# A change to a kernel

A Trainium2 kernel in raw Bass. Each change is traced through the code before it is run; then its result is given, and at the end why.

## The inputs

From the reference program:

~~~python
kernel_name = 'mk_adj_ffn_d2_adj_r2_b4b8c9'
~~~

The reference program's inputs, by name, type and shape:

~~~text
x: float32 [4096, 256]
adj: float32 [4096, 4096]
L0_gnn_W: float32 [256, 256]
L0_gnn_b: float32 [256]
L0_ffn_Wg: float32 [256, 8]
L0_ffn_bg: float32 [8]
L0_ffn_W1: float32 [8, 256, 1024]
L0_ffn_b1: float32 [8, 1024]
L0_ffn_W2: float32 [8, 1024, 256]
L0_ffn_b2: float32 [8, 256]
L1_gnn_W: float32 [256, 256]
L1_gnn_b: float32 [256]
~~~

## The kernel

This version passes the check below. Parts that the changes do not touch are left out, as marked.

~~~python
import concourse.bass as bass
from concourse import mybir
P = 128
T = 4096
NT = T // P
D = 256
DC = D // P
F = 1024
FC = F // P
E = 8
G = 8
NG = NT // G
SWEEP = 1024
NS = T // SWEEP
OT = SWEEP // P
RING = 8
NJG = NT // RING
RING2 = 16
EARLY = 4
HALF_SWEEP = 512
IB = SWEEP // HALF_SWEEP
SLOT = 256
SR = SLOT // P
MAX_SLOTS = (2 * T + E * (SLOT - 1)) // SLOT
MAX_PAIRS = (MAX_SLOTS + 1) // 2
BLOCKS = 2 * MAX_PAIRS * SR
WS = 64.0
YS = 256.0
EPS = 1e-5
# ... lines 30 to 33 left out
ALU = mybir.AluOpType
ACT = mybir.ActivationFunctionType
AX = mybir.AxisListType.X
ds = bass.ds
UNITS = 2 * E * DC
W2_UNIT0 = E * DC
LATE_UNIT0 = 28
LATE_ROWS_UNIT = 24
MIDDLE_RING = 4
PSUM_HOTS = 40
MORE_PAIRS = 2 * MAX_PAIRS
ROW = D + E
HOTS = 8
FLAG = 1.875
SUM_SCALE = 0.25
SUM2_SCALE = 1.0 / 512
W0C = D + 2 + E
class Steps:
    def __init__(self, eng, sem, base=0):
        self.eng, self.sem, self.base, self.n = eng, sem, base, 0
    def did(self, ins):
        ins.then_inc(self.sem, 1)
        self.n += 1
    def wait(self):
        self.eng.wait_ge(self.sem, self.base + self.n)
    def link(self, ins):
        self.did(ins)
        self.wait()
def program(nc, x, adjT, W0, b0, Wg, bg, W1, b1t, W2, b2, WL, bL, identity, upper, out):
    ln_rows = nc.dram_tensor("ln_rows", [T + P, ROW], F32, kind="Internal").ap()
    x_rows = nc.dram_tensor("x_rows", [T + P, D], F32, kind="Internal").ap()
    end = nc.sbuf_usable_end - 32
    bottom = -(-nc.sbuf_base // 64) * 64
    X_AT = (end - NT * D * 4) // 64 * 64
    W_AT = X_AT + NT * D * 4 - UNITS * 2 * 1024 * 2
    size = {F32: 4, F16: 2, I32: 4, I16: 2}
    class Region:
        def __init__(self, at, top):
            self.at, self.top = at, top
        def __call__(self, name, shape, dt):
            n = size[dt]
            for k in shape[1:]:
                n *= k
            t = nc.alloc_sbuf_tensor_at(name, shape, dt, offset=self.at)
            self.at += -(-n // 64) * 64
            assert self.at <= self.top, (name, self.at, self.top)
            return t
# ... lines 81 to 83 left out
    before = keep("before", [P, P], F32)
# ... lines 85 to 121 left out
    WORK_AT = keep.at
# ... lines 123 to 126 left out
    AFTER_AGG = work.at
    HALF_UNIT = 512
    w1_flat = experts[:, 0:W2_UNIT0, :, :].rearrange("p u h (k f) -> p (u h k) f", f=HALF_UNIT)
    def w1_part(half, h):
        return w1_flat[:, ds(half * 2 + h, 1), :].rearrange("p a f -> p (a f)")
    stage = [Region(X_AT + 16384 + k * 4096, end)(f"stage{k}", [P, 1024], F32) for k in range(MIDDLE_RING)]
    late_stage = [Region(W_AT - 16384 + k * 4096, W_AT)(f"late_stage{k}", [P, 1024], F32) for k in range(UNITS - LATE_UNIT0)]
    LATE_AT = W_AT - 16384
    adj_early = [Region(LATE_AT + k * 4096, W_AT)(f"adj_early{k}", [P, SWEEP], F32) for k in range(EARLY)]
    W2_u = W2.rearrange("e (h f p) d -> (e h) p f d", p=P, f=FC // 2)
    pb = [nc.alloc_psum_tensor(f"bank{i}", [P, 512], F32) for i in range(8)]
    sems = {}
    def sem(name):
        if name not in sems:
            sems[name] = nc.alloc_semaphore(name)
        return sems[name]
    def tile_stats(v, st, b, row):
        st.wait()
        st.did(v.memset(carry[:, 0:1], 0.0))
        st.did(v.bn_stats(stats[:, b, :], row))
    def norm_root(a, tag, turn):
        a.wait_ge(sem(tag + "var_ready"), turn + 1)
        a.activation(std[:, :], ve[:, :], ACT.Sqrt).then_inc(sem(tag + "std_ready"), 1)
    def project(pe, dst, hi, lo, cols, w, width):
        k = 0
        for c in range(DC):
            for left, right in ((hi, 0), (lo, 0), (hi, 1)):
                last = pe.matmul(dst, left[:, c, cols], w[:, right, c, 0:width], start=(k == 0), stop=(k == 3 * DC - 1))
                k += 1
        return last
    def flags_of(tile):
        return tile.bitcast(F16).rearrange("p (i two) -> p i two", two=2)[:, :, 1]
# ... lines 159 to 167 left out
    SUM_AT = w.at
    sum_hi = w("sum_hi", [P, DC, SWEEP], F16)
    sum_lo = w("sum_lo", [P, DC, SWEEP], F16)
    SUMS_END = w.at
# ... lines 172 to 174 left out
    SHARED_AT = w.at
# ... lines 176 to 201 left out
    one = w("one", [P, NT], F32)
# ... lines 203 to 235 left out
    mine = lambda s: pb[4 * (s % 2):4 * (s % 2) + 4]
    other = lambda s: pb[4 * ((s + 1) % 2):4 * ((s + 1) % 2) + 4]
    late = other(NS - 1) + mine(NS - 1)
    LAST = D - 1
    BIG = 3.0e38
    UNIT_AT = {}
# ... lines 242 to 245 left out
    def unit_out(u, h):
        return w1_v[:, u, h, :, :]
    def unit_in(t):
        return unit_f[t][:, :].rearrange("p (h f) -> p h f", h=2)
    def middle_stage(u):
        return stage[(u - W2_UNIT0) % MIDDLE_RING]
    def place(n):
        return rows_early[:, n % 4, :] if n < NT // 2 else rows_late[:, n - NT // 2, :]
    def out_row(n, first_tile, tiles, table):
        return table[n * P:(n + tiles) * P, :].rearrange("(n p) d -> p n d", p=P)
    def over_tiles(ap):
        return ap.unsqueeze(1).broadcast_to([P, NT, E])
    def over_experts(ap):
        return ap.unsqueeze(2).broadcast_to([P, NT, E])
    XT_FROM, ROWS_OUT_AT, ROWS_OUT_LAST = 14, 4, 20
    PIECES = ((0, 2), (2, 6), (8, 8), (16, 8), (24, 8))
    with nc.Block() as block:
        @block.sync
        def _(sp):
            def load_unit(u):
                sp.wait_ge(sem("unit_lo"), u + 1)
                sp.dma_start(unit_f[u % 2][:, :], W1_unit[u]).then_inc(sem(f"unit_loaded{u % 2}"), 16)
# ... lines 268 to 280 left out
            def store_x1(g):
                sp.wait_ge(sem("x1_ready"), (g + 1) * G)
                sp.dma_start(x_rows[g * G * P:(g + 1) * G * P, :].rearrange("(n p) d -> p n d", p=P), agg[:, g * G:(g + 1) * G, :]
                             ).then_inc(sem("x1_stored"), 16)
            def store_rows(g):
                sp.wait_ge(sem("rows_lo_ready"), (g + 1) * G)
                k = g * G - NT // 2
                sp.dma_start(ln_rows[g * G * P:(g + 1) * G * P, 0:D].rearrange("(n p) d -> p n d", p=P), rows_late[:, k:k + G, :].bitcast(F32)
                             ).then_inc(sem("late_stored"), 16)
            def load_middle_unit(u):
                k = u - W2_UNIT0
                if k >= MIDDLE_RING:
                    sp.wait_ge(sem("middle_lo"), k - MIDDLE_RING + 1)
                sp.dma_start(middle_stage(u)[:, :].rearrange("p (f d) -> p f d", d=D), W2_u[k]
                             ).then_inc(sem(f"middle_loaded{k % MIDDLE_RING}"), 16)
# ... lines 296 to 338 left out
            def split_row(n, i):
                pool.wait_ge(sem("hid_hi_ready"), n + 1)
                pool.tensor_tensor(feat0[:, n, 1, 0:LAST], xn[:, i, 0:LAST], feat0[:, n, 0, 0:LAST], ALU.subtract
                                   ).then_inc(sem("hid_lo_ready"), 1)
# ... lines 343 to 356 left out
            def load_x_again(m):
                if m >= G // 2:
                    pool.wait_ge(sem("x1_ready"), 2 * m + 2 - G)
                k = 2 * m % G
                pool.dma_start(x_ring[:, k:k + 2, :], x_v[:, 2 * m:2 * m + 2, :]).then_inc(sem(f"x_again{m % (G // 2)}"), 16)
            def low_row(n):
                pool.wait_ge(sem("rows_hi_ready"), n + 1)
                pool.tensor_tensor(place(n)[:, D:2 * D], xn8[:, n % G, :], place(n)[:, 0:D], ALU.subtract
                                   ).then_inc(sem("rows_lo_ready"), 1)
            def store_pair(n):
                pool.wait_ge(sem("rows_lo_ready"), n + 2)
                pool.dma_start(ln_rows[n * P:(n + 2) * P, 0:D].rearrange("(n p) d -> p n d", p=P), rows_early[:, n % 4:n % 4 + 2, :].bitcast(F32)
                               ).then_inc(sem(f"early_stored{n // 2 % 2}"), 16)
# ... lines 370 to 387 left out
            def split_middle(u):
                pool.wait_ge(sem("middle_hi"), 2 * (u - W2_UNIT0) + 2)
                pool.tensor_tensor(experts[:, u, 1, :], middle_stage(u)[:, :], experts[:, u, 0, :], ALU.subtract
                                   ).then_inc(sem("middle_lo"), 1)
# ... lines 392 to 404 left out
        def _(v):
# ... lines 406 to 409 left out
            def row_factors(g):
                at, tiles = PIECES[g]
                part = slice(at, at + tiles)
                v.wait_ge(sem(f"x_loaded{g}"), 16)
                st.wait()
# ... lines 415 to 429 left out
            def rows(g):
                at, tiles = PIECES[g]
                for n in range(at, at + tiles):
                    v.wait_ge(sem("hid_lo_ready"), n + 1)
                    v.tensor_scalar(xn[:, n % 2, :], agg[:, n, :], mv0[:, n, 0:1], r[:, n:n + 1], ALU.subtract, ALU.mult
                                    ).then_inc(sem("xn_ready"), 1)
            def split_unit(u):
                v.wait_ge(sem("unit_hi"), u + 1)
                v.scalar_tensor_tensor(out=unit_out(u, 1), in0=unit_in(u % 2), scalar=WS, in1=unit_out(u, 0),
                                       op0=ALU.mult, op1=ALU.subtract).then_inc(sem("unit_lo"), 1)
            def low_sums(s):
                for k in range(4):
                    ib, c = k // DC, k % DC
                    v.wait_ge(sem("sum_hi_ready"), s * 4 + k + 1)
                    v.scalar_tensor_tensor(out=sum_lo[:, c, ib * HALF_SWEEP:(ib + 1) * HALF_SWEEP], in0=mine(s)[k][:, :],
                                           scalar=SUM_SCALE, in1=sum_hi[:, c, ib * HALF_SWEEP:(ib + 1) * HALF_SWEEP],
                                           op0=ALU.mult, op1=ALU.subtract).then_inc(sem("sum_lo_ready"), 1)
            def take_rows(n):
                bank = other(n // OT + 1)[n % OT % 4]
                v.wait_ge(sem("agg_ps_ready"), n + 1)
                v.tensor_copy(tail[:, n, :], bank[:, D:W0C])
                v.tensor_copy(agg[:, n, :], bank[:, 0:D]).then_inc(sem("agg_taken"), 1)
# ... lines 452 to 466 left out
            def split_w0():
                for k, ws in enumerate((w0s, wLs)):
                    v.wait_ge(sem("w_hi_ready"), k + 1)
                    v.scalar_tensor_tensor(out=ws[:, 1, :, 0:D], in0=w_f[:, k, :, :], scalar=WS, in1=ws[:, 0, :, 0:D],
                                           op0=ALU.mult, op1=ALU.subtract).then_inc(sem("w_lo_ready"), 1)
            def take_w0T():
                v.wait_ge(sem("w0T_ps_ready"), 1)
                v.tensor_copy(w0T[:, :, :].rearrange("p c n -> p (c n)"), pb[7][:, :]).then_inc(sem("w0T_ready"), 1)
            def split_w0g():
                v.wait_ge(sem("w0g_ps_ready"), 1)
                w0g = pb[7][:, 0:DC * E].rearrange("p (c e) -> p c e", c=DC)
                v.tensor_scalar(w0s[:, 0, :, D + 2:W0C], w0g, WS, None, ALU.mult).then_inc(sem("w0g_ready"), 1)
                v.wait_ge(sem("w0g_ready"), 1)
                v.scalar_tensor_tensor(out=w0s[:, 1, :, D + 2:W0C], in0=w0g, scalar=WS, in1=w0s[:, 0, :, D + 2:W0C],
                                       op0=ALU.mult, op1=ALU.subtract).then_inc(sem("w0g_ready"), 1)
            def take_transposed(n):
                v.wait_ge(sem("xT_ps_ready"), n + 1)
                if n >= 2:
                    v.wait_ge(sem("xT_used"), n - 1)
                v.tensor_copy(xT[n % 2][:, :, :, :].rearrange("p h c n -> p (h c n)"), pb[4 + n % 2][:, 0:D].bitcast(F16)
                              ).then_inc(sem("xT_ready"), 1)
            def take_x_gates():
                st = Steps(v, sem("v_xg"))
                v.wait_ge(sem("xT_used"), NT)
                sums = pb[6][:, :].rearrange("p (n h e) -> p n h e", n=NT, h=2)
                st.link(v.tensor_copy(xg[:, :, :], sums[:, :, 0, :]))
                st.link(v.tensor_tensor(xg[:, :, :], sums[:, :, 1, :], xg[:, :, :], ALU.add))
                st.link(v.scalar_tensor_tensor(out=t1[:, :], in0=var[:, :], scalar=1.0 / WS, in1=r[:, :], op0=ALU.mult, op1=ALU.mult))
                v.tensor_tensor(xg[:, :, :], xg[:, :, :], over_experts(t1[:, :]), ALU.mult).then_inc(sem("xg_taken"), 1)
            def take_numbers():
                v.wait_ge(sem("numbers_set"), 5)
                v.wait_ge(sem("consts_loaded"), 16 * len(consts))
                for dst, src in ((val, val_i), (count16, count_i), (spare, spare_i), (before16, before)):
                    v.tensor_copy(dst[:, :], src[:, :]).then_inc(sem("numbers_taken"), 1)
                for e in range(E):
                    v.memset(rev[:, e:e + 1], float(E - e)).then_inc(sem("numbers_taken"), 1)
# ... lines 503 to 533 left out
            def degrees(at, tiles):
                part = slice(at, at + tiles)
                v.wait_ge(sem("deg_ready"), RING + 3 * NT + at + tiles)
                st.link(v.tensor_reduce(dg[:, part], degp[:, :, part].rearrange("p s j -> p j s"), AX, ALU.add))
                st.link(v.tensor_scalar(dg[:, part], dg[:, part], WS * FLAG * SUM_SCALE, None, ALU.mult))
                st.link(v.reciprocal(rdeg[:, part], dg[:, part]))
            def x_pair(n):
                if n % 2 == 0:
                    m = n // 2
                    v.wait_ge(sem(f"x_again{m % (G // 2)}"), m // (G // 2) * 16 + 16)
            def add_mean(n):
                x_pair(n)
                v.scalar_tensor_tensor(out=agg[:, n, :], in0=agg[:, n, :], scalar=rdeg[:, n:n + 1], in1=x_ring[:, n % G, :],
                                       op0=ALU.mult, op1=ALU.add).then_inc(sem("x1_ready"), 1)
            def add_late_mean(n, bank):
                x_pair(n)
                v.wait_ge(sem("agg_ps_ready"), n + 1)
                if n < 3 * G:
                    v.tensor_copy(tail[:, n, :], bank[:, D:W0C])
                v.scalar_tensor_tensor(out=agg[:, n, :], in0=bank[:, 0:D], scalar=rdeg[:, n:n + 1], in1=x_ring[:, n % G, :],
                                       op0=ALU.mult, op1=ALU.add).then_inc(sem("x1_ready"), 1)
            def row_stats(n):
                st.wait()
                st.did(v.memset(carry[:, 0:1], 0.0))
                v.wait_ge(sem("x1_ready"), n + 1)
                st.did(v.bn_stats(stats[:, n % G, :], agg[:, n, :]))
            def row_roots(g, meanwhile=None):
                part = slice(g * G, (g + 1) * G)
                st.wait()
                st.did(v.memset(carry[:, 1:2], 0.0))
# ... lines 564 to 578 left out
            def normalise(n):
                v.tensor_scalar(xn8[:, n % G, :], agg[:, n, :], mv[:, n % G, 0:1], r1[:, n:n + 1], ALU.subtract, ALU.mult
                                ).then_inc(sem("xn8_ready"), 1)
# ... lines 582 to 620 left out
            def pick(scores, best, one_hot):
                st.link(v.tensor_reduce(best, scores, AX, ALU.max))
                st.link(v.tensor_tensor(key, scores, over_experts(best), ALU.is_equal))
                st.link(v.tensor_tensor(key, key, over_tiles(rev[:, :]), ALU.mult))
                st.link(v.tensor_reduce(nearest[:, :], key, AX, ALU.max))
                st.wait()
                v.tensor_tensor(one_hot, key, over_experts(nearest[:, :]), ALU.is_equal).then_inc(sem("choice_ready"), 1)
# ... lines 628 to 666 left out
            for q in range(2 * NT):
# ... lines 668 to 684 left out
                if q == 3 * HOTS:
# ... lines 686 to 688 left out
                    st.link(v.tensor_reduce(slots_f, past, AX, ALU.add))
                    st.did(v.tensor_scalar(table[:, 0:2 * MAX_PAIRS], slots_f, float(E - 1), None, ALU.min))
                    st.link(v.tensor_scalar(table[:, MORE_PAIRS:MORE_PAIRS + 1], end_at[:, E - 1:E], -1.0, None, ALU.add))
                    st.link(v.tensor_single_scalar(table[:, MORE_PAIRS:MORE_PAIRS + 1], table[:, MORE_PAIRS:MORE_PAIRS + 1],
# ... lines 693 to 702 left out
        def _(a):
# ... lines 704 to 706 left out
            def row_roots(g):
                at, tiles = PIECES[g]
                part = slice(at, at + tiles)
                a.wait_ge(sem("n0_var_ready"), g + 1)
                a.activation(norm0[4][:, part], norm0[0][:, part], ACT.Sqrt).then_inc(sem("n0_std_ready"), 1)
            def high_row(n):
                a.wait_ge(sem("xn_ready"), n + 1)
                a.copy(feat0[:, n, 0, 0:LAST], xn[:, n % 2, 0:LAST]).then_inc(sem("hid_hi_ready"), 1)
            def add_degree(s, j):
                a.wait_ge(sem(f"adj_full{j % RING}"), (s * (NT // RING) + j // RING) * 16 + 16)
                a.wait_ge(sem("deg_ready"), s * NT + j + RING)
                a.activation(spent[:, :], adj_f[j % RING][:, :], ACT.Copy, accum_out=degp[:, s, j:j + 1]
                             ).then_inc(sem("deg_ready"), 1)
                if (s, j) in UNIT_AT:
                    u = UNIT_AT[s, j]
                    a.wait_ge(sem(f"unit_loaded{u % 2}"), u // 2 * 16 + 16)
                    a.mul(unit_out(u, 0), unit_in(u % 2), WS).then_inc(sem("unit_hi"), 1)
            def high_sums(s):
                a.wait_ge(sem("adj_used"), (s + 1) * NT + RING)
                if s:
                    a.wait_ge(sem("agg_ps_ready"), s * OT)
                for k in range(4):
                    ib, c = k // DC, k % DC
                    a.activation(sum_hi[:, c, ib * HALF_SWEEP:(ib + 1) * HALF_SWEEP], mine(s)[k][:, :], ACT.Copy,
                                 scale=SUM_SCALE).then_inc(sem("sum_hi_ready"), 1)
            def late_root(g):
                a.wait_ge(sem("n1_var_ready"), g + 1)
                a.activation(std[:, :], ve[:, :], ACT.Sqrt).then_inc(sem("n1_std_ready"), 1)
            def normalise(n):
                a.wait_ge(sem("shift_ready"), n // G)
                a.wait_ge(sem("rows_lo_ready"), n - G + 1)
                a.activation(xn8[:, n % G, :], agg[:, n, :], ACT.Identity, bias=shift1[:, n:n + 1], scale=r1[:, n:n + 1]
                             ).then_inc(sem("xn8_ready"), 1)
            def high_late_row(n):
                a.wait_ge(sem("xn8_ready"), n + 1)
                if 4 <= n < NT // 2:
                    a.wait_ge(sem(f"early_stored{n // 2 % 2}"), n // 4 * 16)
                if n == NT // 2:
                    a.wait_ge(sem("adj_used"), 3 * NT + 28 + RING)
                a.copy(place(n)[:, 0:D], xn8[:, n % G, :]).then_inc(sem("rows_hi_ready"), 1)
            def take_tail(n):
                a.wait_ge(sem("x1_ready"), n + 1)
                a.copy(tail[:, n, :], late[n - 3 * G][:, D:W0C]).then_inc(sem("tail_taken"), 1)
# ... lines 750 to 781 left out
            def high_middle(u):
                k = u - W2_UNIT0
                a.wait_ge(sem(f"middle_loaded{k % MIDDLE_RING}"), k // MIDDLE_RING * 16 + 16)
                if u == LATE_ROWS_UNIT:
                    a.wait_ge(sem("late_stored"), 16 * 2)
                a.mul(experts[:, u, 0, :], middle_stage(u)[:, :], WS).then_inc(sem("middle_hi"), 1)
                a.mul(middle_stage(u)[:, :], middle_stage(u)[:, :], WS).then_inc(sem("middle_hi"), 1)
# ... lines 789 to 816 left out
        def _(pe):
            pe.sem_inc(sem("adj_used"), RING)
            def tile_sums(s, j):
                pe.wait_ge(sem(f"adj_full{j % RING}"), (s * (NT // RING) + j // RING) * 16 + 16)
                if s == 0:
                    pe.wait_ge(sem("hid_lo_ready"), j + 1 + 2)
                for h in range(2):
                    for c in range(DC):
                        for ib in range(IB):
                            last = pe.matmul(mine(s)[ib * DC + c][:, :], feat0[:, j, h, c * P:(c + 1) * P],
                                             adj_0[j % RING][:, ib * HALF_SWEEP:(ib + 1) * HALF_SWEEP],
                                             start=(j == 0 and h == 0), stop=(j == NT - 1 and h == 1))
                last.then_inc(sem("adj_used"), 1)
            def rows_out(n, bank):
                k = n % OT
                project(pe, bank[:, 0:W0C], sum_hi, sum_lo, slice(k * P, (k + 1) * P), w0s, W0C).then_inc(sem("agg_ps_ready"), 1)
            def transpose_row(n):
                pe.wait_ge(sem("hid_lo_ready"), n + 1 + 2)
                if n >= 2:
                    pe.wait_ge(sem("xT_ready"), n - 1)
                dst = pb[4 + n % 2][:, 0:D].bitcast(F16).rearrange("p (h c n) -> p h c n", h=2, c=DC)
                for h in range(2):
                    for c in range(DC):
                        last = pe.transpose(dst[:, h, c, :], feat0[:, n, h, c * P:(c + 1) * P], ident16[:, :])
                last.then_inc(sem("xT_ps_ready"), 1)
            def gate_row(n):
                pe.wait_ge(sem("xT_ready"), n + 1)
                k = 0
                for c in range(DC):
                    for h, width in ((0, 2 * E), (1, E)):
                        last = pe.matmul(pb[6][:, n * 2 * E:n * 2 * E + width], xT[n % 2][:, h, c, :],
                                         wgx16[:, c, :, :].rearrange("p h e -> p (h e)")[:, 0:width],
                                         start=(k == 0), stop=(k == 3))
                        k += 1
                last.then_inc(sem("xT_used"), 1)
            def weight_work(j):
                if j == 10:
                    pe.wait_ge(sem("weights_loaded"), 16 * len(weights))
                    for c in range(DC):
                        last = pe.matmul(pb[7][:, 0:E], ones[:, :], wg_sb[:, c, :], start=(c == 0), stop=(c == DC - 1))
                    last.then_inc(sem("wg_sum_ready"), 1)
                if j == 16:
                    pe.wait_ge(sem("b0_loaded"), 16)
                    pe.wait_ge(sem("wgc_ready"), 1)
                    for kc in range(DC):
                        for c in range(DC):
                            last = pe.transpose(pb[7][:, kc * D + c * P:kc * D + (c + 1) * P], w_f[:, 0, c, kc * P:(kc + 1) * P], ident[:, :])
                    last.then_inc(sem("w0T_ps_ready"), 1)
                if j == 28:
                    pe.wait_ge(sem("w0T_ready"), 1)
                    for c in range(DC):
                        for kc in range(DC):
                            last = pe.matmul(pb[7][:, c * E:(c + 1) * E], w0T[:, kc, c * P:(c + 1) * P], wgc[:, kc, :],
                                             start=(kc == 0), stop=(kc == DC - 1))
                    last.then_inc(sem("w0g_ps_ready"), 1)
            pe.wait_ge(sem("ones_set"), 6)
            pe.wait_ge(sem("hid_hi_ready"), 1)
# ... lines 874 to 931 left out
    FQ = FC // 2
    AHEAD = 4
# ... lines 934 to 937 left out
    UH = 1024 // D
    with nc.Block() as block:
        @block.sync
        def _(sp):
            sp.dma_start(b2_all[:, :, :].rearrange("p e n -> p (e n)"), b2.rearrange("(a e) n -> a (e n)", a=1).partition_broadcast(P)
                         ).then_inc(sem("b2_loaded"), 16)
            sp.wait_ge(sem("w2_parts"), UNITS - W2_UNIT0)
            for j in range(EARLY):
                sp.dma_start(adj_early[j][:, :], adj_v[j, :, 0:SWEEP]).then_inc(sem(f"adj_g_full{j}"), 16)
        @block.gpsimd
        def _(pool):
            pool.sem_inc(sem("y_free"), 2)
            more = pool.value_load(table[0:1, MORE_PAIRS:MORE_PAIRS + 1], min_val=T // SLOT - 1, max_val=MAX_PAIRS - 1)
            def gather(i, indices, at):
                for r in range(SR):
                    pool.indirect_dma_start(rows[i][:, r, :], None, ln_rows[:, :],
                                            bass.IndirectOffsetOnAxis(ap=indices[:, at + r:at + r + 1], axis=0)
                                            ).then_inc(sem(f"rows_loaded{i}"), 16)
            def add_rows(i, r):
                pool.indirect_dma_start(x_rows[:, :], bass.IndirectOffsetOnAxis(ap=token[i][:, r:r + 1], axis=0),
                                        y[i][:, r, :], None, compute_op=ALU.add).then_inc(sem("landed"), 16)
            def landed_until(s, r):
                pool.wait_ge(sem("landed"), (s * SR + r) * 16 + 16)
                pool.sem_inc(sem("waited"), 1)
            def take_tokens(s, i):
                pool.tensor_copy(token[i][:, :], tokens[:, ds(s * SR, (AHEAD + 1) * SR)]).then_inc(sem("token_ready"), 1)
                pool.wait_ge(sem("token_ready"), s + 1 + 1)
            def scaled(s):
                pool.wait_ge(sem("y_scaled"), (s + 2) * SR)
                pool.sem_inc(sem("waited"), 1)
            assert SR == 2 and AHEAD == 4
            pool.tensor_copy(first_tokens[:, :], tokens[:, 0:AHEAD * SR]).then_inc(sem("token_ready"), 1)
            pool.wait_ge(sem("token_ready"), 1)
            gather(0, first_tokens, 0)
            gather(1, first_tokens, SR)
            for i in range(2):
                pool.wait_ge(sem(f"rows_loaded{i}"), 16 * SR)
                pool.wait_ge(sem("rT_ps_ready"), i + 1 + 1)
                pool.wait_ge(sem("gates_taken"), i + 1)
                gather(i, first_tokens, (2 + i) * SR)
            take_tokens(0, 0)
            with pool.Fori(0, more) as pr:
                for k in range(2):
                    s = pr * 2 + k
                    scaled(s)
                    add_rows(k, 0)
                    pool.wait_ge(sem("rT_ps_ready"), s + 2 + 1 + 1)
                    pool.wait_ge(sem("gates_taken"), s + 2 + 1)
                    pool.sem_inc(sem("waited"), 1)
                    gather(k, token[k], AHEAD * SR)
                    landed_until(s, 0)
                    add_rows(k, 1)
                    pool.wait_ge(sem(f"rows_loaded{1 - k}"), (pr + (k + 2)) * (16 * SR))
                    take_tokens(s + 1, 1 - k)
                    landed_until(s, 1)
                    pool.sem_inc(sem("y_free"), 1)
            for k in range(2):
                s = more * 2 + k
                scaled(s)
                add_rows(k, 0)
                landed_until(s, 0)
                add_rows(k, 1)
                if k == 0:
                    pool.wait_ge(sem("rows_loaded1"), more * (16 * SR) + 2 * 16 * SR)
                    take_tokens(s + 1, 1)
                landed_until(s, 1)
            pool.wait_ge(sem("rows_loaded0"), more * (16 * SR) + 2 * 16 * SR)
            pool.sem_inc(sem("slots_done"), 1)
        @block.tensor
        def _(pe):
            pe.sem_inc(sem("rT_ps_ready"), 1)
            pe.sem_inc(sem("y_ps_ready"), 2)
            more = pe.value_load(table[0:1, MORE_PAIRS:MORE_PAIRS + 1], min_val=T // SLOT - 1, max_val=MAX_PAIRS - 1)
            def transposes(i):
                dst = pb[i][:, :].bitcast(F16).rearrange("p (h c n) -> p h c n", h=2, c=DC)
                for h in range(2):
                    for c in range(DC):
                        for r in range(SR):
                            last = pe.transpose(dst[:, h, c, r * P:(r + 1) * P],
                                                rows[i][:, r, 0:D].bitcast(F16)[:, h * D + c * P:h * D + (c + 1) * P], ident16[:, :])
                last.then_inc(sem("rT_ps_ready"), 1)
            def expert_of(s):
                return pe.value_load(table[0:1, ds(s, 1)], min_val=0, max_val=E - 1)
            def first_layer(s, i):
                e = expert_of(s)
                pe.wait_ge(sem("rT_ready"), s + 1 + 1)
                for q in range(FQ):
                    pe.wait_ge(sem("act_f_ready"), s * FQ + q + 1)
                    for k in range(2):
                        f = 2 * q + k
                        m = 0
                        for c in range(DC):
                            for wh, xh in ((0, 0), (0, 1), (1, 0)):
                                last = pe.matmul(pb[2 + q][:, k * SLOT:(k + 1) * SLOT],
                                                 w1_part(e * DC + (f // FQ * W2_UNIT0 + c), wh)[:, (f % FQ) * P:(f % FQ + 1) * P],
                                                 rT[i][:, xh, c, :], start=(m == 0), stop=(m == 5))
                                m += 1
                    last.then_inc(sem("act_ps_ready"), 1)
            def next_transposes(s, i, loads):
                pe.wait_ge(sem(f"rows_loaded{i}"), loads * (16 * SR))
                pe.wait_ge(sem("rT_ready"), s)
                transposes(i)
            def second_layer(s, i):
# ... lines 1041 to 1043 left out
                for q in range(FQ):
                    pe.wait_ge(sem("act_h_ready"), s * FQ + q + 1 + FQ)
                    for k in range(2):
                        f = 2 * q + k
                        for ah, wh in ((0, 0), (0, 1), (1, 0)):
                            for r in range(SR):
                                last = pe.matmul(pb[6 + r][:, 0:D], act_h[i][:, ah, f, r * P:(r + 1) * P],
                                                 experts[:, ds(e * DC + (W2_UNIT0 + f // UH), 1), wh,
                                                         (f % UH) * D:(f % UH + 1) * D].rearrange("p a n -> p (a n)"),
                                                 start=(f == 0 and (ah, wh) == (0, 0)), stop=(f == FC - 1 and ah == 1))
                last.then_inc(sem("y_ps_ready"), 1)
            pe.wait_ge(sem("rows_loaded0"), 16 * SR)
            transposes(0)
# ... lines 1057 to 1069 left out
        def _(a):
# ... lines 1071 to 1073 left out
            with a.Fori(0, more + 1) as pr:
                for i in range(2):
                    s = pr * 2 + i
                    e = a.value_load(table[0:1, ds(s, 1)], min_val=0, max_val=E - 1)
                    for q in range(FQ):
                        a.wait_ge(sem("act_ps_ready"), s * FQ + q + 1)
                        a.wait_ge(sem("act_h_ready"), s * FQ + q + 1)
                        for k in range(2):
                            last = a.activation(act_f[q][:, k, :], pb[2 + q][:, k * SLOT:(k + 1) * SLOT], ACT.Gelu,
                                                bias=b1_sb[:, ds(e * FC + (2 * q + k), 1)], scale=1.0 / WS)
                        last.then_inc(sem("act_f_ready"), 1)
        @block.vector
        def _(v):
# ... lines 1087 to 1091 left out
            def take_rows(i):
                v.tensor_copy(rT[i][:, :, :, :].rearrange("p h c n -> p (h c n)"), pb[i][:, :].bitcast(F16)
                              ).then_inc(sem("rT_ready"), 1)
            def split_hidden(s, i):
                v.wait_ge(sem("y_ps_ready"), s + 1)
                for q in range(FQ):
                    v.wait_ge(sem("act_f_ready"), s * FQ + q + 1 + FQ)
                    hi = act_h[i][:, 0, 2 * q:2 * q + 2, :]
                    v.tensor_copy(hi, act_f[q][:, :, :]).then_inc(sem("act_hi_ready"), 1)
                    v.wait_ge(sem("act_hi_ready"), s * FQ + q + 1)
                    v.tensor_tensor(act_h[i][:, 1, 2 * q:2 * q + 2, :], act_f[q][:, :, :], hi, ALU.subtract
                                    ).then_inc(sem("act_h_ready"), 1)
            def next_rows(s, i):
                e = v.value_load(table[0:1, ds(s, 1)], min_val=0, max_val=E - 1)
                v.wait_ge(sem("rT_ps_ready"), s + 1 + 1)
                take_rows(i)
                v.tensor_copy(gates[:, ds(s * SR, SR)], row_gates[i][:, :, ds(e, 1)].rearrange("p r a -> p (r a)")
                              ).then_inc(sem("gates_taken"), 1)
            def split_late(k):
                v.wait_ge(sem("late_hi"), k + 1)
                v.scalar_tensor_tensor(out=experts[:, LATE_UNIT0 + k, 1, :], in0=late_stage[k][:, :], scalar=WS,
                                       in1=experts[:, LATE_UNIT0 + k, 0, :], op0=ALU.mult, op1=ALU.subtract
                                       ).then_inc(sem("w2_parts"), 1)
            def take_y(s, i):
# ... lines 1116 to 1119 left out
                for r in range(SR):
                    last = v.scalar_tensor_tensor(out=y_f[:, r, :], in0=pb[6 + r][:, 0:D], scalar=1.0 / WS,
                                                  in1=b2_all[:, ds(e, 1), :].rearrange("p a d -> p (a d)"),
                                                  op0=ALU.mult, op1=ALU.add)
                last.then_inc(sem("y_taken"), 1)
                v.wait_ge(sem("y_taken"), s + 1 + 2)
                v.wait_ge(sem("y_free"), s + 1)
# ... lines 1127 to 1145 left out
    w = Region(WORK_AT, LATE_AT)
    feat = w("feat", [P, NT, 2, D], F16)
    agg_hi = w("agg_hi", [P, DC, SWEEP], F16)
    agg_lo = w("agg_lo", [P, DC, SWEEP], F16)
    w = Region(W_AT, X_AT)
    adj_g = adj_early + [w(f"adj_g{b}", [P, SWEEP], F32) for b in range(EARLY, RING2)]
    adj_1 = [flags_of(adj_g[b][:, :]) for b in range(RING2)]
    scale = w("scale", [P, G], F32)
    scaled = w("scaled", [P, 2, D], F32)
# ... lines 1155 to 1164 left out
    LOOKED = 112
    z = w("z", [P, G, LOOKED], F32)
    rank = w("rank", [P, 3 * 16], F32)
    step16_i = w("step16_i", [P, 16], I32)
    step16 = w("step16", [P, 16], F32)
    hot = w("hot", [P, G, 3 * 16], F32)
    top = w("top", [P, G, 3], F32)
    idx = w("idx", [P, G, 3], F32)
    idx_i = w("idx_i", [P, G, 3], I32)
    val = w("val", [P, G], F32)
    val_i = w("val_i", [P, G], I32)
    sh_i = w("sh_i", [P, 2, G], I32)
    sh_f = w("sh_f", [P, 2, G], F32)
    flag = w("flag", [P, G, 3], F32)
    act2 = w("act2", [P, 2, G], F32)
    res = w("res", [P, G], F32)
    res_i = w("res_i", [P, G], I32)
    nib_i = w("nib_i", [P, G, 2], I32)
    nib = w("nib", [P, G, 2], F32)
    add32 = w("add32", [P, G, 2, 16], F32)
    out_v = out.rearrange("(n p) d -> p n d", p=P)
    x2_v = x_rows[0:T, :].rearrange("(n p) d -> p n d", p=P)
    MARK, OP_SHL, OP_SHR, ALU_LO, OUTPUT_LO = 0, 39, 40, 64, 128
    assert ALU_LO + 48 == LOOKED
    GROUPS = ((0, 8), (8, 8), (16, 8), (24, 4), (28, 4))
    LAST_GROUP = len(GROUPS) - 1
    assert sum(tiles for _, tiles in GROUPS) == NT
    ROWS_FROM = 3
    last_banks = [pb[k] for k in (2, 3, 6, 7)]
    def halves(s):
        return GROUPS[s][1] * P // HALF_SWEEP
    def sums_before(s):
        return sum(halves(i) * DC for i in range(s))
    def slot_of(s, j):
        return (s * NT + j) % RING2
    def loads_of(s, j):
        return ((s * NT + j) // RING2 + 1) * 16
    def own(s, j):
        return GROUPS[s][0] <= j < GROUPS[s][0] + GROUPS[s][1]
    def bank_of(s, k):
        return last_banks[k] if s == LAST_GROUP else other(s + 1)[k % 4]
    with nc.Block() as block:
        @block.sync
        def _(sp):
            def load_x2(g):
                at, tiles = PIECES[g]
                sp.dma_start(x_sb[:, at:at + tiles, :], x2_v[:, at:at + tiles, :]).then_inc(sem(f"x_loaded{g}"), 16)
            def load_tile(s, j):
                at, tiles = GROUPS[s]
                sp.wait_ge(sem("adj_g_used"), s * NT + j + 1)
                sp.dma_start(adj_g[slot_of(s, j)][:, 0:tiles * P], adj_v[j, :, at * P:(at + tiles) * P]
                             ).then_inc(sem(f"adj_g_full{slot_of(s, j)}"), 16)
            load_x2(0)
            for g in range(1, len(PIECES)):
                load_x2(g)
                if g < 4:
                    for j in range(g * 4, g * 4 + 4):
                        load_tile(0, j)
            for s in range(len(GROUPS)):
                for j in range(16 if s == 0 else 0, NT):
                    load_tile(s, j)
            at, tiles = GROUPS[LAST_GROUP]
            sp.wait_ge(sem("out_ready"), LAST_GROUP + 1)
            sp.dma_start(out_v[:, at:at + tiles, :], made[LAST_GROUP % 2][:, 0:tiles, :]).then_inc(sem("last_stored"), 16)
            sp.wait_ge(sem("last_stored"), 16)
        @block.gpsimd
        def _(pool):
            pool.iota(step16_i[:, :], [[1, 16]], base=0, channel_multiplier=0).then_inc(sem("step16_ready"), 1)
            def add_self(s, t):
                k = t - GROUPS[s][0]
                square_block = adj_g[slot_of(s, t)][:, k * P:(k + 1) * P]
                pool.wait_ge(sem(f"adj_g_full{slot_of(s, t)}"), loads_of(s, t))
                pool.tensor_tensor(square_block, square_block, grow[:, :], ALU.mult).then_inc(sem("self_scaled"), 1)
                pool.wait_ge(sem("self_scaled"), t + 1)
                pool.tensor_tensor(square_block, square_block, ident[:, :], ALU.add).then_inc(sem("self_added"), 1)
            def store(s):
                at, tiles = GROUPS[s]
                pool.wait_ge(sem("out_ready"), s + 1)
                pool.dma_start(out_v[:, at:at + tiles, :], made[s % 2][:, 0:tiles, :]).then_inc(sem(f"out_stored{s % 2}"), 16)
            pool.sem_inc(sem("feat_ready"), 2)
            pool.wait_ge(sem("grow_ready"), 1)
            for n in range(NT):
                if own(0, n):
                    add_self(0, n)
                pool.wait_ge(sem("feat_hi_ready"), n + 1)
                pool.tensor_tensor(feat[:, n, 1, :], scaled[:, n % 2, :], feat[:, n, 0, :], ALU.subtract
                                   ).then_inc(sem("feat_ready"), 1)
            for s in range(1, len(GROUPS)):
                at, tiles = GROUPS[s]
                for t in range(at, at + tiles):
                    add_self(s, t)
# ... lines 1256 to 1259 left out
        def _(v):
# ... lines 1261 to 1263 left out
            def count_roots():
                st = Steps(v, sem("v_root"))
                st.link(v.tensor_scalar(cnt[:, :], tail[:, :, 0], 1.0 / (FLAG * SUM_SCALE), 1.0, ALU.mult, ALU.add))
                v.tensor_scalar(root_in[:, :], cnt[:, :], 1e-30, None, ALU.max).then_inc(sem("cnt_ready"), 1)
                v.wait_ge(sem("cnt_root"), 1)
                st.link(v.reciprocal(dinv[:, :], root[:, :]))
                st.link(v.tensor_tensor(square[:, :], dinv[:, :], dinv[:, :], ALU.mult))
                st.link(v.tensor_tensor(root[:, :], square[:, :], root_in[:, :], ALU.mult))
                st.link(v.tensor_scalar(square[:, :], root[:, :], -0.5, 1.5, ALU.mult, ALU.add))
                st.link(v.tensor_tensor(root[:, :], square[:, :], dinv[:, :], ALU.mult))
                st.link(v.scalar_tensor_tensor(out=dinv[:, :], in0=cnt[:, :], scalar=0.0, in1=root[:, :],
                                               op0=ALU.is_gt, op1=ALU.mult))
            count_roots()
            st = Steps(v, sem("v_const2"))
            st.did(v.tensor_scalar(dinv_y[:, :], dinv[:, :], 1.0 / (YS * FLAG * SUM2_SCALE * WS), None, ALU.mult))
            v.wait_ge(sem("step16_ready"), 1)
            st.link(v.tensor_copy(step16[:, :], step16_i[:, :]))
            for k in range(3):
                st.did(v.tensor_scalar(rank[:, k * 16:(k + 1) * 16], step16[:, :], -1.0, 16.0, ALU.mult, ALU.add))
            st.wait()
            def factors(st, tiles, tag, turn):
                part = slice(0, tiles)
                st.wait()
                st.did(v.memset(carry[:, 1:2], 0.0))
                for b in range(tiles):
                    st.did(v.bn_aggr(mv[:, b, :], stats[:, b, :]))
                st.wait()
                v.tensor_scalar(ve[:, part], mv[:, part, 1], EPS, None, ALU.add).then_inc(sem(tag + "var_ready"), 1)
                v.wait_ge(sem(tag + "std_ready"), turn + 1)
                st.link(v.reciprocal(rstd[:, part], std[:, part]))
                st.link(v.tensor_tensor(nt1[:, part], rstd[:, part], rstd[:, part], ALU.mult))
                st.link(v.tensor_tensor(nt2[:, part], nt1[:, part], ve[:, part], ALU.mult))
                st.link(v.tensor_scalar(nt1[:, part], nt2[:, part], -0.5, 1.5, ALU.mult, ALU.add))
                st.link(v.tensor_tensor(rstd[:, part], nt1[:, part], rstd[:, part], ALU.mult))
            def low_sums(s):
                for k in range(halves(s) * DC):
                    ib, c = k // DC, k % DC
                    v.wait_ge(sem("agg_hi_ready"), sums_before(s) + k + 1)
                    v.scalar_tensor_tensor(out=agg_lo[:, c, ib * HALF_SWEEP:(ib + 1) * HALF_SWEEP], in0=mine(s)[k][:, :],
                                           scalar=SUM2_SCALE, in1=agg_hi[:, c, ib * HALF_SWEEP:(ib + 1) * HALF_SWEEP],
                                           op0=ALU.mult, op1=ALU.subtract).then_inc(sem("agg_lo_ready"), 1)
            def add_bias(n, bank):
                v.wait_ge(sem("proj_ps_ready"), n + 1)
                v.wait_ge(sem("x3_ready"), n + 1)
                v.scalar_tensor_tensor(out=proj[:, n % 2, :], in0=bank[:, 0:D], scalar=dinv_y[:, n:n + 1], in1=bL_all[:, :],
                                       op0=ALU.mult, op1=ALU.add).then_inc(sem("proj_ready"), 1)
            def add_relu(n):
                v.wait_ge(sem("proj_ready"), n + 1 + 4)
                v.scalar_tensor_tensor(out=x_sb[:, n, :], in0=proj[:, n % 2, :], scalar=0.0, in1=x_sb[:, n, :],
                                       op0=ALU.max, op1=ALU.add).then_inc(sem("x3_ready"), 1)
            def finish_rows(s, st):
                n, tiles = GROUPS[s]
                part = slice(0, tiles)
                factors(st, tiles, "n3_", s)
                if s:
                    v.wait_ge(sem("out_made"), n)
                st.link(v.tensor_scalar(factor[:, part], rstd[:, part], 1.0, None, ALU.add))
                v.scalar_tensor_tensor(out=shift[:, part], in0=mv[:, part, 0], scalar=-1.0, in1=rstd[:, part],
                                       op0=ALU.mult, op1=ALU.mult).then_inc(sem("factors_ready"), 1)
                for b in range(tiles):
                    st.did(v.tensor_scalar(z[:, b, :], x_sb[:, n + b, 0:LOOKED], mv[:, b, 0:1], rstd[:, b:b + 1],
                                           ALU.subtract, ALU.mult))
                st.wait()
                hot_s, top_s, idx_s, idx_is = hot[:, part, :], top[:, part, :], idx[:, part, :], idx_i[:, part, :]
# ... lines 1328 to 1348 left out
                st.link(v.tensor_tensor(res[:, part], res[:, part], sh_f[:, 0, part], ALU.add))
                st.link(v.tensor_scalar(res_i[:, part], res[:, part], 0.0, 255.0, ALU.max, ALU.min))
                st.did(v.tensor_single_scalar(nib_i[:, part, 0], res_i[:, part], 15, ALU.bitwise_and))
                st.did(v.tensor_single_scalar(nib_i[:, part, 1], res_i[:, part], 4, ALU.arith_shift_right))
# ... lines 1353 to 1372 left out
                for k in range(tiles):
                    v.wait_ge(sem("feat_ready"), at + k + 1)
                    v.tensor_scalar(scaled[:, (at + k) % 2, :], x_sb[:, at + k, :], mv[:, k, 0:1], scale[:, k:k + 1],
                                    ALU.subtract, ALU.mult).then_inc(sem("scaled_ready"), 1)
            st = Steps(v, sem("v_norm3"))
            for s, (n, tiles) in enumerate(GROUPS):
                low_sums(s)
                for k in range(tiles + 2):
                    if k < tiles:
                        add_bias(n + k, bank_of(s, k))
                    if 1 <= k <= tiles:
                        add_relu(n + k - 1)
                    if k >= 2:
                        v.wait_ge(sem("x3_ready"), n + k - 2 + 1 + 2)
                        tile_stats(v, st, k - 2, x_sb[:, n + k - 2, :])
                finish_rows(s, st)
        @block.scalar
        def _(a):
            def high_sums(s):
                a.wait_ge(sem("adj_g_used"), (s + 1) * NT + RING2)
                if s:
                    a.wait_ge(sem("proj_ps_ready"), GROUPS[s][0])
                for k in range(halves(s) * DC):
                    ib, c = k // DC, k % DC
                    a.activation(agg_hi[:, c, ib * HALF_SWEEP:(ib + 1) * HALF_SWEEP], mine(s)[k][:, :], ACT.Copy,
                                 scale=SUM2_SCALE).then_inc(sem("agg_hi_ready"), 1)
            def make_rows(s):
                n, tiles = GROUPS[s]
                a.wait_ge(sem("factors_ready"), s + 1)
                if s >= 2:
                    a.wait_ge(sem(f"out_stored{s % 2}"), s // 2 * 16)
                for b in range(tiles):
                    a.activation(made[s % 2][:, b, :], x_sb[:, n + b, :], ACT.Identity, bias=shift[:, b:b + 1], scale=factor[:, b:b + 1]
                                 ).then_inc(sem("out_made"), 1)
            a.wait_ge(sem("cnt_ready"), 1)
            a.activation(root[:, :], root_in[:, :], ACT.Sqrt).then_inc(sem("cnt_root"), 1)
            for g, (at, tiles) in enumerate(PIECES):
                norm_root(a, "n2_", g)
                for n in range(at, at + tiles):
                    a.wait_ge(sem("scaled_ready"), n + 1)
                    a.copy(feat[:, n, 0, :], scaled[:, n % 2, :]).then_inc(sem("feat_hi_ready"), 1)
            for s in range(len(GROUPS)):
                high_sums(s)
                norm_root(a, "n3_", s)
                make_rows(s)
        @block.tensor
        def _(pe):
            pe.sem_inc(sem("adj_g_used"), RING2)
            def tile_sums(s, j):
                b = slot_of(s, j)
                pe.wait_ge(sem(f"adj_g_full{b}"), loads_of(s, j))
                if s == 0:
                    pe.wait_ge(sem("feat_ready"), j + 1 + 2)
                if own(s, j):
                    pe.wait_ge(sem("self_added"), j + 1)
                for h in range(2):
                    for c in range(DC):
                        for ib in range(halves(s)):
                            last = pe.matmul(mine(s)[ib * DC + c][:, :], feat[:, j, h, c * P:(c + 1) * P],
                                             adj_1[b][:, ib * HALF_SWEEP:(ib + 1) * HALF_SWEEP],
                                             start=(j == 0 and h == 0), stop=(j == NT - 1 and h == 1))
                last.then_inc(sem("adj_g_used"), 1)
            def rows_out(s, k):
                project(pe, bank_of(s, k)[:, 0:D], agg_hi, agg_lo, slice(k * P, (k + 1) * P), wLs, D).then_inc(sem("proj_ps_ready"), 1)
            for s in range(len(GROUPS)):
                if s >= 2:
                    pe.wait_ge(sem("proj_ready"), GROUPS[s - 1][0] + 4)
                for j in range(NT):
                    tile_sums(s, j)
                    k = j - ROWS_FROM
                    if s and 0 <= k < GROUPS[s - 1][1]:
                        if k == 0:
                            pe.wait_ge(sem("agg_lo_ready"), sums_before(s))
                        if k >= 4:
                            pe.wait_ge(sem("proj_ready"), GROUPS[s - 1][0] + k + 1)
                        rows_out(s - 1, k)
            pe.wait_ge(sem("agg_lo_ready"), sums_before(len(GROUPS)))
            pe.wait_ge(sem("proj_ready"), GROUPS[LAST_GROUP][0] + 4)
            for k in range(GROUPS[LAST_GROUP][1]):
                rows_out(LAST_GROUP, k)
def kernel(x, adj, L0_gnn_W, L0_gnn_b, L0_ffn_Wg, L0_ffn_bg, L0_ffn_W1, L0_ffn_b1, L0_ffn_W2, L0_ffn_b2, L1_gnn_W, L1_gnn_b):
    import numpy as np
    import concourse.bacc as bacc
    from concourse.bass_utils import run_bass_kernel_spmd
# ... lines 1457 to 1470 left out
    args = [nc.dram_tensor(k, a.shape, mybir.dt.from_np(a.dtype), kind="ExternalInput").ap() for k, a in arrays.items()]
    out = nc.dram_tensor("out", (T, D), F32, kind="ExternalOutput").ap()
    program(nc, *args, out)
    r = run_bass_kernel_spmd(nc, [arrays], core_ids=[0])
    return r.results[0]["out"]
~~~

## The check

Each version is built for the chip and then run in the instruction-level simulator with its race detector on. The run must end, and the outputs must be finite and agree with the reference within bounds. A version can fail by a data race, a semaphore race, a deadlock, NaN or inf, wrong values, a read of memory that it has not written, or a refusal by the build. The simulator fills memory that was never written with NaN and refuses most reads of bytes that still belong to an earlier tile. The race detector takes semaphore waits and drains, with what follows from them, as order. Queue order serves between TensorE's matmuls and transposes, except in the row-tile case below; on another engine it does not order a compute instruction's write after an earlier compute instruction's read, whatever the distance. It also counts as data races, when nothing orders them, two engines on one PSUM bank and 32-partition quadrant, reads included; two matmuls from different row tiles of one tiling mode into one bank and quadrant; and two Pool instructions in which different Q7 cores both read or both write the same 16 partitions, the cores being counted from each operand's start partition. A wait on an engine's compute instruction covers its earlier compute instructions. Most reads of SBUF or PSUM bytes last written under another tensor's name are refused, padding included.

## Change 1, to the kernel above

~~~diff
--- before.py
+++ after.py
@@ -981,12 +981,11 @@
                     s = pr * 2 + k
                     scaled(s)
                     add_rows(k, 0)
+                    add_rows(k, 1)
                     pool.wait_ge(sem("rT_ps_ready"), s + 2 + 1 + 1)
                     pool.wait_ge(sem("gates_taken"), s + 2 + 1)
                     pool.sem_inc(sem("waited"), 1)
                     gather(k, token[k], AHEAD * SR)
-                    landed_until(s, 0)
-                    add_rows(k, 1)
                     pool.wait_ge(sem(f"rows_loaded{1 - k}"), (pr + (k + 2)) * (16 * SR))
                     take_tokens(s + 1, 1 - k)
                     landed_until(s, 1)
@@ -995,7 +994,6 @@
                 s = more * 2 + k
                 scaled(s)
                 add_rows(k, 0)
-                landed_until(s, 0)
                 add_rows(k, 1)
                 if k == 0:
                     pool.wait_ge(sem("rows_loaded1"), more * (16 * SR) + 2 * 16 * SR)
~~~

### Trace

1. Hunk by hunk.
   - Hunk 1, in the body of `pool.Fori(0, more)`: `add_rows(k, 1)` moves up to stand right after `add_rows(k, 0)`. `landed_until(s, 0)` and its `waited` increment go. Touched: `x_rows`, `y[k]`, `token[k]`, semaphores `landed` and `waited`.
   - Hunk 2, in the last two slots: `landed_until(s, 0)` between the two `add_rows` goes. Same buffers and semaphores.

2. Is `y[k][:, 1, :]` written before the earlier second add reads it? `scaled(s)` waits for `y_scaled >= (s + 2) * SR`: 4 at s=0, 6 at s=1, 14 at s=5. One wait precedes both adds and no finer wait for r=1 stood in the passing version, so the second add leans on the same wait as before. The producing lines in `take_y` are partly left out. The new position asks nothing new of them.

3. Is `token[k]` ready for r=1? The add reads `token[k][:, 1:2]`. `take_tokens(s, k)` copies (AHEAD+1)*SR = 10 columns and waits for `token_ready >= s + 2`, one trip earlier (or before the loop for s=0). Columns 0 and 1 arrive in that one copy, so r=0 and r=1 are equally covered.

4. Can `token[k]` or `y[k]` be overwritten while the second add still reads? `take_tokens(s + 1, 1 - k)` writes the other buffer. The rewrite of `token[k]` happens in trip s+1, after `landed_until(s, 1)`. `y_free` is raised after that same wait, so the reuse of `y[k]` remains behind it.

5. Can the remaining `landed` wait be met by the wrong increments? For s=0 it waits for (0*2+1)*16+16 = 32, with two DMAs giving 16 each. For s=1: 64 after four. For a middle s=10: 352 after 22. The target always equals every increment issued so far, so partial completions of one DMA cannot stand in for the other. The removed wait at 16 would have been ambiguous with both in flight, but it is gone. No printed line waits on `waited`, so its lower count starves nothing shown.

6. The order between the two adds themselves. Before, `landed_until(s, 0)` made Pool wait for 16 at s=0 before it issued the second. Now these stand back to back:
   `pool.indirect_dma_start(x_rows[:, :], ... token[i][:, r:r + 1] ..., compute_op=ALU.add)` for r=0 and then r=1. Both read and write `x_rows`, and no wait lies between. The Trainium skill's DMA page states that two DMAs through the same engine or queue are not ordered and that an accumulating DMA beside another access to the same bytes needs the earlier one's semaphore. Issue order on Pool therefore closes nothing.

7. Do the two adds name the same bytes? One slot is 256 positions of one expert. A token chooses an expert at most once if its two choices differ, so real rows in the two halves should be distinct. The padding is the other case. `x_rows` has shape [T + P, D], which leaves P = 128 rows beyond the T = 4096 tokens. A DMA names 128 rows, one per partition, and its indices must be unique.

8. Are there padded positions in both halves? MAX_SLOTS = (8192 + 8*255)//256 = 39, MAX_PAIRS = 20, and slots are rounded up per expert to 256. An expert whose count leaves a nonzero remainder below 128, say 50, gives r=0 78 padded positions and r=1 128. Those 206 positions have only 128 spare rows, so if padding goes there the halves must share at least 78. An empty slot that fills up the last pair would share all 128. With eight experts at least one such remainder is very likely. The lines that fill `tokens` with `spare` are left out, but the table size leaves no other spare rows.

9. Would the overlap be harmless? The numbers in spare rows do not reach `x2_v`, which reads `x_rows[0:T, :]`, so final values should stay right. The check, however, counts unordered accesses to DRAM bytes whatever the value's use. If the detector takes the operand `x_rows[:, :]` whole, the adds overlap at s=0 already.

10. Hunk 2 has the same pair for s = more*2 and more*2+1, with only `landed_until(s, 1)` afterwards. It comes after the loop, and is exposed in the same way, all the more as an empty padding slot would stand there.

11. Weighing: the semaphore arithmetic, `y` and `token` hold. The two accumulating DMAs on `x_rows` are left unordered, with shared spare rows, or the whole table as operand. Forecast: a data race in DRAM, met in the pair loop; wrong values are less likely, since shared rows are padding.

Verdict before the run: it fails with a data race (chance of passing: 14 in 100).

### Result

The version failed with a data race.

~~~text
RaceCondition: Single-core race (core 0)
READ(x_rows) without proper synchronization with prior op WRITE(x_rows) that updates landed to 144, but this READ only waited on landed >= 128. Both are SDMA packets (numbered per (queue, engine) ring, over the whole run, in the order their producers registered them): prior is packet #51 on SWDGE queue 0 (qPoolDynamic) engine 0; current is packet #52 on SWDGE queue 0 (qPoolDynamic) engine 0: same ring (engine 0), but no packet from #51 up to (not including) #52 carries DMB, and a bit on the later packet itself orders nothing before it. Remedy: DMB on the earlier packet (or one between them) if [cut]
Prior Instruction I-4765 :  PL DMACopy out=[dt.float32@x_rows_set:[[256, 4224], [1, 256]]] in=[dt.float32@y0_4688_set:[[512, 128], [1, 256]], dt.int32@token0_4691_set:[[10, 128], [1, 1]], R[Pool_last_index_4763]] queue=qPoolDynamic mode=Copy oob_is_err=True cce_op=AluOpType.add single_packet=False ant_dge_precooked=False  update:S[landed]+=16
Current Instruction I-4768 :  PL DMACopy out=[dt.float32@x_rows_set:[[256, 4224], [1, 256]]] in=[dt.float32@y0_4688_set+256:[[512, 128], [1, 256]], dt.int32@token0_4691_set+1:[[10, 128], [1, 1]], R[Pool_last_index_4766]] queue=qPoolDynamic mode=Copy oob_is_err=True cce_op=AluOpType.add single_packet=False ant_dge_precooked=False  update:S[landed]+=16
~~~

## Why change 1 failed

Another version passed the same check. Against the failing version (the hunks that bear on the fault; 4 others are left out):

~~~diff
--- before.py
+++ after.py
@@ -981,11 +981,12 @@
                     s = pr * 2 + k
                     scaled(s)
                     add_rows(k, 0)
-                    add_rows(k, 1)
                     pool.wait_ge(sem("rT_ps_ready"), s + 2 + 1 + 1)
                     pool.wait_ge(sem("gates_taken"), s + 2 + 1)
                     pool.sem_inc(sem("waited"), 1)
                     gather(k, token[k], AHEAD * SR)
+                    landed_until(s, 0)
+                    add_rows(k, 1)
                     pool.wait_ge(sem(f"rows_loaded{1 - k}"), (pr + (k + 2)) * (16 * SR))
                     take_tokens(s + 1, 1 - k)
                     landed_until(s, 1)
@@ -994,6 +995,7 @@
                 s = more * 2 + k
                 scaled(s)
                 add_rows(k, 0)
+                landed_until(s, 0)
                 add_rows(k, 1)
                 if k == 0:
                     pool.wait_ge(sem("rows_loaded1"), more * (16 * SR) + 2 * 16 * SR)
~~~

The fault is the pair `add_rows(k, 0)` and `add_rows(k, 1)` issued with no wait between. Each is an accumulating DMA: it reads its destination rows of `x_rows` and writes them later. The message puts `landed` at 144 after the prior add and at 128 in the last wait. Since (4·2+0)·16+16 = 144 and (3·2+1)·16+16 = 128, this is slot s=4, k=0, pr=2. The operands `y0` and `y0+256` agree, and `more` is at least 15, so it lies inside the `Fori`. The last wait on `landed` before the pair is the previous trip's `landed_until(s, 1)`, at s=3.

The shared rows are likely padding in the T..T+P spare rows; the lines filling `tokens` are left out. A partial last slot of an expert whose count leaves a nonzero remainder below 128 would give this.

The deciding rule comes from the message (same ring, no DMB) and the Trainium skill's DMA page: a queue does not order two DMAs, and an accumulate must wait for the earlier one's semaphore. Restoring `landed_until(s, 0)` in loop and tail is that wait, so it cures the race.

On a chip a lost addition would be real, but if the rows are spare, `x2_v = x_rows[0:T, :]` never reads them, so the output stands (not run).

The trace in hindsight. The forecast was right. Step 6 decided it, with steps 7 and 8 supplying the shared rows. Recounted: waits 4, 6, 14 for `y_scaled`; 32, 64, 352 for `landed`; 39 slots, 20 pairs; 78 shared rows in the example.

Step 9 left open whether the detector takes `x_rows[:, :]` whole "at s=0 already". The result points against it: the report is at `landed` 144, not 16, so overlap was likely judged by the rows actually named, even though the printed operand spans all 4224. Step 11's pair loop is confirmed by s=4. Steps 8 and 10 rested on the unprinted filling of `tokens`; which rows collided is still not shown. No second fault was named.

To carry over. When a wait between two accumulating indirect DMAs into one table is removed, check whether their index sets can share a row, padding rows included; issue order on one queue does not order them.
